# A change to a kernel

A Trainium2 kernel in raw Bass. Each change is traced through the code before it is run; then its result is given, and at the end why.

## The kernel

This version passes the check below. Parts that the changes do not touch are left out, as marked.

~~~python
from contextlib import ExitStack
import concourse.bass as bass
from concourse import mybir
P = 128
F32 = mybir.dt.float32
BF16 = mybir.dt.bfloat16
I32 = mybir.dt.int32
I16 = mybir.dt.int16
ALU = mybir.AluOpType
ACT = mybir.ActivationFunctionType
X = mybir.AxisListType.X
BIG = 1.0e30
# ... lines 13 to 15 left out
SLOPE = 0.2
def graph_layers(nc, x, xT, src, dst, etype, w0, w1, W, WT, attn_src, attn_dst, out):
    N, D = x.shape
    E = src.shape[0]
    R = W.shape[0]
    H, HD = attn_src.shape
    DC = D // P
    NT = -(-N // P) + 1
    NP_ = NT * P
    ET = -(-E // P)
    TAIL = E - (ET - 1) * P
    CHUNKS = 16
    LEN = -(-(ET + NT - 2) // CHUNKS)
    STEPS = CHUNKS * LEN
    BLK = -(-STEPS // P)
    KP = BLK * P
    FULL = (ET - 1) // P
    REST = (ET - 1) - FULL * P
    RH = R * H
    SCAN = LEN * P
    NACC = 4
    assert P == CHUNKS * H and  D == H * HD
    def dram(name, shape, dt):
        return nc.dram_tensor(name, shape, dt, kind="Internal").ap()
    edge_rows_d = dram("edge_rows_d", [KP, 4 * P], F32)
# ... lines 41 to 48 stand in the diff
    carry_d = dram("carry_d", [P, 2], F32)
    with ExitStack() as ctx:
        def sb(name, shape, dt):
            return ctx.enter_context(nc.sbuf_tensor(name, shape, dt))
        def sem(name):
            return ctx.enter_context(nc.semaphore(name))
        nodes = sb("nodes", [P, NT * D], F32)
        region = sb("region", [P, 2 * DC * NP_], F32)
        ZW = STEPS * H
        edge_z = sb("edge_z", [P, ZW], F32)
        dst_t = sb("dst_t", [P, KP], F32)
        type_t = sb("type_t", [P, KP], F32)
        local_t = sb("local_t", [P, KP], F32)
        idx_t = sb("idx_t", [P, KP], I32)
        mask_t = sb("mask_t", [P, KP], F32)
        ident = sb("ident", [P, P], F32)
        iota_row = sb("iota_row", [P, P], F32)
        before = sb("before", [P, P], BF16)
        part = sb("part", [P, 1], F32)
        minus_half = sb("minus_half", [P, 1], F32)
        iota8 = sb("iota8", [P, R], F32)
        idx_slot = sb("idx_slot", [P, 16], I32)
        ps = ctx.enter_context(nc.psum_tensor("ps", [P, 8, 512], F32))
        HALF = DC * NP_
        assert D * NT <= HALF
        def view(base, at, *shape):
            n = 1
            for s in shape:
                n *= s
            v = base[:, at:at + n]
            names = "abcd"[:len(shape)]
            if len(shape) > 1:
                v = v.rearrange(f"p ({' '.join(names)}) -> p {' '.join(names)}",
                                **{k: s for k, s in zip(names, shape)})
            return v
# ... lines 84 to 128 left out
        xs = [view(edge_z, o + DC * P * h, DC, P) for h in range(2)]; o += 2 * DC * P
        sums = [sb("sums0", [P, 4, D], F32)]
        zeros = sums[0][:, :, :].rearrange("p u n -> p (u n)")[:, 0:NZ]
        sums.append(view(edge_z, o, 4, D)); o += 4 * D
        eqj = view(edge_z, o, 2 * P).bitcast(BF16).rearrange("p (u e) -> p u e", u=4); o += 2 * P
        assert o <= ZW
        row16 = [sb(f"row16_{h}", [P, 4, P], I16) for h in range(2)]
        dup = sb("dup", [P, 8], F32)
        dup2 = sb("dup2", [P, 8], F32)
        o = 2 * KP + 2 * DC * D
        parts = [view(edge_z, o + NACC * D * h, NACC, D) for h in range(1)]; o += NACC * D
        parts.append(sums[0])
        o2 = 2 * KP + 2 * DC * D + 512 + 512 + 1024 + 2 * DC * P
# ... lines 142 to 148 stand in the diff
        veps = [sb(f"veps{h}", [P, 1], F32) for h in range(2)]
        agg2 = [sb(f"agg2_{h}", [P, 2], F32) for h in range(2)]
        rstd = [sb(f"rstd{h}", [P, 1], F32) for h in range(2)]
# ... lines 152 to 158 stand in the diff
        bsel = view(region, o, 4, H); o += 4 * H
# ... lines 160 to 167 stand in the diff
        keep = view(region, o, SCAN + 1); o += SCAN + 1
        d_row = view(region, o, P + 1); o += P + 1
        s_row = view(region, o, P); o += P
        run = view(region, o, P); o += P
# ... lines 172 to 175 left out
        d_prev = view(region, o, 1); o += 1
        d_next = view(region, o, 1); o += 1
        k_first = view(region, o, 2); o += 2
        ends = view(region, o, 4); o += 4
# ... lines 180 to 185 stand in the diff
        AW = D + H
        o = 0
        acc = view(region, o, NT * AW); o += NT * AW
        h_slot = view(region, o, 16, D); o += 16 * D
# ... lines 190 to 192 left out
        w_col = view(region, o, 16, H); o += P
        den = [view(region, o + 2 * H * h, 2, H) for h in range(2)]; o += 4 * H
        res = [view(region, o + D * h, D) for h in range(2)]; o += 2 * D
        fin = [view(region, o + D * h, D) for h in range(2)]; o += 2 * D
        assert o <= 2 * HALF
# ... lines 198 to 206 stand in the diff
            den_made rden_made res_made sum_made fstats_made fstats_seen faggr_made fveps_made frstd_made
            fin_made""".split()
# ... lines 209 to 223 stand in the diff
        stored = [sem(f"stored{h}") for h in range(2)]
        h_stored = [sem(f"h_stored{q}") for q in range(4)]
        scattered = [[sem(f"scattered{h}{u}") for u in range(4)] for h in range(2)]
        gath = [sem(f"gath{k}") for k in range(16)]
        block = ctx.enter_context(nc.Block())
        ds = bass.ds
        NQ = STEPS // 4
        ITN = NT // 2
        ITS = LEN
        assert NT % 2 == 0 and NT < ITS
        SU = {}
        def rows_left(eng, h, times):
            if isinstance(times, int) and times <= 0:
                return
            for u in range(4):
                eng.wait_ge(scattered[h][u], 16 * times)
        def read_tiles(eng, at, n):
# ... lines 241 to 246 stand in the diff
            def do(ins):
                n[0] += 1
                ins.then_inc(setup, 1)
                v.wait_ge(setup, n[0])
# ... lines 251 to 253 left out
            v.memset(xT_sb[:, :, N:NP_], 0.0).then_inc(pads_set, 1)
# ... lines 255 to 257 left out
            do(v.tensor_copy(part[:, :], pt_i))
            do(v.tensor_copy(iota8[:, :], it_i[:, 0:R]))
# ... lines 260 to 267 left out
            for b in range(BLK):
                last = v.tensor_scalar(kf[:, b:b + 1], kh[:, 2:3], float(P // CHUNKS * b), None, ALU.add)
            do(last)
            v.wait_ge(edges_in, 16 * 9)
            for a in range(3):
                last = v.tensor_copy(rows_f[:, :, a * P:(a + 1) * P], rows_i[:, a, :, :])
# ... lines 274 to 279 left out
            for b in range(BLK):
                last = v.tensor_scalar(cf[:, b:b + 1], cf[:, b:b + 1], part[:, 0:1], float(P * b), ALU.add, ALU.add)
# ... lines 282 to 299 left out
            for c in range(DC):
                for a in range(2):
                    last = v.tensor_scalar(blk[:, c, a * H + 4 * c:a * H + 4 * c + 4], hsel[:, 0:4],
# ... lines 303 to 306 left out
            for b in range(BLK):
                last = v.tensor_scalar(step_local[:, b, :], step_f[:, b, 0:P], j128[:, b:b + 1], None, ALU.subtract)
# ... lines 309 to 327 left out
            for c in range(DC):
                v.tensor_copy(wab[:, c, 0:RH].rearrange("p (r h) -> p r h", r=R), wps[:, c, :, 0, :])
                last = v.tensor_copy(wab[:, c, RH:2 * RH].rearrange("p (h r) -> p r h", r=R), wps[:, c, :, 1, :])
# ... lines 331 to 338 left out
            def match_sources(it):
                for q in range(4):
# ... lines 341 to 345 left out
                    for u in range(4):
                        last = v.tensor_scalar(eq[h][:, u, :], row16[h][:, u, :], src_t[:, ds(k + u, 1)],
                                               None, ALU.is_equal)
                    last.then_inc(onehots, 1)
                    v.wait_ge(onehots, g + 1)
                    for u in range(4):
                        last = v.tensor_tensor_reduce(out=eqj[:, u, :], in0=eq[h][:, u, :], in1=before[:, :], scale=1.0,
                                                      scalar=0.0, op0=ALU.mult, op1=ALU.add,
                                                      accum_out=dup[:, 4 * h + u:4 * h + u + 1])
                    last.then_inc(eq_used, 1)
                    v.wait_ge(eq_used, g + 3)
                    v.scalar_tensor_tensor(out=dup2[:, 4 * h:4 * h + 4], in0=dup[:, 4 * h:4 * h + 4], scalar=1.0,
                                           in1=trash_t[:, ds(k, 4)], op0=ALU.min,
                                           op1=ALU.mult).then_inc(dup_scaled, 1)
                    v.wait_ge(dup_scaled, g + 1)
                    rows_left(v, h, 2 * it + q // 2 - 1)
                    v.tensor_tensor(idx_slot[:, 4 * q:4 * q + 4], dup2[:, 4 * h:4 * h + 4],
                                    src_t[:, ds(k, 4)], ALU.add).then_inc(slots_ready, 1)
            match_sources(0)
            with v.Fori(1, ITS) as it:
                match_sources(it)
            v.wait_ge(sums_copied, NQ + 2)
            v.wait_ge(x_in, 32)
            for h in range(2):
# ... lines 370 to 379 stand in the diff
                    v.tensor_tensor(tmp[h], ps[:, h, 0:D], tmp[h], ALU.add).then_inc(x0_used, 1)
                for h in range(2):
                    v.wait_ge(x0_used, 2 * it + h + 3)
                    v.scalar_tensor_tensor(out=tmp[h], in0=tmp[h], scalar=0.0, in1=nodes[:, ds((2 * it + h) * D, D)],
                                           op0=ALU.max, op1=ALU.add).then_inc(relu_made, 1)
                for h in range(2):
                    v.wait_ge(relu_made, 2 * it + h + 1)
                    v.bn_stats(stats[h][:, :], tmp[h]).then_inc(stats_made, 1)
                for h in range(2):
                    v.wait_ge(stats_made, 2 * it + h + 1)
                    v.sem_inc(stats_seen, 1)
                    v.bn_aggr(agg2[h][:, :], stats[h][:, :]).then_inc(aggr_made, 1)
                for h in range(2):
                    v.wait_ge(aggr_made, 2 * it + h + 1)
                    v.tensor_scalar(veps[h][:, :], agg2[h][:, 1:2], LN_EPS, None, ALU.add).then_inc(veps_made, 1)
                for h in range(2):
                    v.wait_ge(rstd_made, 2 * it + h + 1)
                    v.wait_ge(xt_ps, 2 * it + h + 1)
# ... lines 398 to 404 stand in the diff
            v.memset(lmax, 0.0).then_inc(keep_made, 1)
            v.wait_ge(first_turned, 1)
            v.tensor_copy(d_first, ps[:, 5, 0:1])
            v.tensor_copy(d_row[:, 0:1], ps[:, 5, 0:1]).then_inc(first_out, 1)
# ... lines 409 to 461 stand in the diff
            v.tensor_tensor(k_first[:, 0:1], d_first, d_prev, ALU.is_equal)
            v.tensor_tensor(k_first[:, 1:2], d_row[:, 0:1], d_next, ALU.is_equal).then_inc(ends_made, 1)
            v.wait_ge(ends_made, 2)
# ... lines 465 to 468 left out
            v.tensor_tensor(ends[:, 1:2], lead[:, P - 1:P], k_first[:, 0:1], ALU.mult)
            v.tensor_tensor(ends[:, 3:4], lead[:, P - 1:P], k_first[:, 1:2], ALU.mult).then_inc(ends_made, 1)
            v.memset(cres[0:H, 0, 0:1], 0.0)
            v.memset(cres[0:H, 1, CHUNKS:CHUNKS + 1], 0.0)
            v.wait_ge(ends_io, 32)
            v.tensor_tensor_scan(cres[0:H, 0, 1:CHUNKS + 1], crow[0:H, :, 1], crow[0:H, :, 0], 0.0, ALU.mult, ALU.max)
            v.tensor_tensor_scan(cres[0:H, 1, 0:CHUNKS][:, ::-1], crow[0:H, :, 3][:, ::-1], crow[0:H, :, 2][:, ::-1],
                                 0.0, ALU.mult, ALU.max).then_inc(ends_made, 1)
            v.wait_ge(carry_io, 48)
            v.tensor_tensor_scan(fwd, keep[:, 0:SCAN], s_T, carry[:, 0:1], ALU.mult, ALU.max).then_inc(shifted, 1)
            v.wait_ge(shifted, 1)
            v.tensor_tensor_scan(fwd[:, ::-1], keep[:, 1:SCAN + 1][:, ::-1], fwd[:, ::-1], carry[:, 1:2],
                                 ALU.mult, ALU.max).then_inc(shifted, 1)
            v.wait_ge(shifted, 2)
            v.tensor_tensor(s_T, s_T, fwd, ALU.subtract).then_inc(shifted, 1)
# ... lines 484 to 486 left out
            def add_sums(g, tile):
                for u in range(4):
                    v.wait_ge(segs, 4 * g + u + 9)
                    v.wait_ge(added, 4 * g + u + 4)
                    v.tensor_tensor(acc[:, ds(tile[u] * AW, AW)], ps[:, u, 0:AW], acc[:, ds(tile[u] * AW, AW)],
                                    ALU.add).then_inc(added, 1)
            def weigh(it, q):
# ... lines 494 to 498 left out
                for u in range(4):
                    v.wait_ge(gath[4 * q + u], 16 * (ITS + it + 1))
# ... lines 501 to 551 left out
        def _(sp):
# ... lines 553 to 577 left out
            sp.dma_start(step_rows_d.rearrange("(b p) a e -> p b a e", p=P), step16).then_inc(steps_stored, 16)
# ... lines 579 to 581 left out
            def source_rows(it):
                for q in range(4):
                    sp.wait_ge(eq_used, 4 * it + q + 1)
                    sp.dma_start(row16[q % 2][:, :, :],
                                 step_rows_d[ds(16 * it + 4 * q, 4), 0, :].partition_broadcast(P)).then_inc(row_in[q % 2], 16)
            source_rows(0)
            sp.wait_ge(setup, SU["end"])
# ... lines 589 to 594 left out
            with sp.Fori(1, ITS) as it:
                source_rows(it)
            for h in range(2):
                rows_left(sp, h, 2 * ITS)
            with sp.Fori(0, ITN) as it:
                for h in range(2):
# ... lines 601 to 638 stand in the diff
            sp.wait_ge(ends_made, 3)
            sp.dma_start(ends_d, ends).then_inc(ends_io, 16)
            sp.wait_ge(ends_io, 16)
            sp.dma_start(crow[0:H, :, :], ends_d.rearrange("(c h) f -> h c f", h=H)).then_inc(ends_io, 16)
            sp.wait_ge(ends_made, 4)
            for a in range(2):
                sp.dma_start(carry_d.rearrange("(c h) f -> h f c", h=H)[:, a, :],
                             cres[0:H, a, a:a + CHUNKS], allow_slow_non_contiguous=True).then_inc(carry_io, 16)
            sp.wait_ge(carry_io, 32)
            sp.dma_start(carry, carry_d).then_inc(carry_io, 16)
            with sp.Fori(0, (NT - 2) // 2) as it:
                for h in range(2):
                    sp.wait_ge(fin_made, 2 * it + h + 3)
                    sp.dma_start(out[ds((2 * it + h) * P, P), :], fin[h]).then_inc(stored[h], 16)
            sp.wait_ge(fin_made, NT - 2 + 3)
            sp.dma_start(out[(NT - 2) * P:N, :], fin[0][0:N - (NT - 2) * P, :]).then_inc(stored[0], 16)
            sp.wait_ge(stored[0], 16 * ((NT - 2) // 2 + 2))
            sp.wait_ge(stored[1], 16 * ((NT - 2) // 2 + 1))
        @block.gpsimd
        def _(g):
# ... lines 659 to 668 left out
            def scatter(it):
                for q in range(4):
# ... lines 671 to 673 left out
                    for u in range(4):
                        if not isinstance(it, int) or q:
                            g.wait_ge(scattered[1 - h][u], 16 * (2 * it + (q + 1) // 2))
                        g.sem_inc(pool_turns, 1)
                        g.indirect_dma_start(sums_d[u],
                                             bass.IndirectOffsetOnAxis(ap=idx_slot[:, 4 * q + u:4 * q + u + 1], axis=0),
                                             sums[h][:, u, :], None, bounds_check=node_bound, oob_is_err=True,
                                             compute_op=ALU.add).then_inc(scattered[h][u], 16)
            g.wait_ge(zeroed, 16 * NACC)
            scatter(0)
            with g.Fori(1, ITS) as it:
                scatter(it)
# ... lines 686 to 699 stand in the diff
                    g.sem_inc(pool_turns, 1)
                    for u in range(4):
                        k = 4 * q + u
                        g.indirect_dma_start(a_slot[:, k, :], None, a_rows,
                                             bass.IndirectOffsetOnAxis(ap=idx_slot[:, k:k + 1], axis=0),
                                             bounds_check=row_bound, oob_is_err=True).then_inc(gath[k], 16)
            for q in range(4):
                g.wait_ge(h_stored[q], 16 * (NT + 1))
# ... lines 708 to 714 stand in the diff
                        g.indirect_dma_start(h_slot[:, k, :], None, h_rows,
                                             bass.IndirectOffsetOnAxis(ap=idx_slot[:, k:k + 1], axis=0),
                                             bounds_check=row_bound, oob_is_err=True).then_inc(gath[k], 16)
            with g.Fori(0, ITN) as it:
# ... lines 719 to 722 left out
        def _(a):
# ... lines 724 to 726 left out
            a.sem_inc(y_done, 2)
            with a.Fori(0, ITN) as it:
                for h in range(2):
                    a.wait_ge(y_ps, 2 * it + h + 1)
                    a.copy(xs0[h], xT_sb[:, :, ds((2 * it + h) * P, P)]).then_inc(y_x, 1)
                for h in range(2):
                    a.wait_ge(y_ps, 2 * it + h + 3)
                    a.copy(y_sb[:, ds((2 * it + h) * D, D)], ps[:, h, 0:D]).then_inc(y_done, 1)
            for b in range(BLK):
# ... lines 736 to 740 left out
                a.copy(src_t[:, cols], bank[:, P:2 * P]).then_inc(tables_out, 1)
            a.sem_inc(counts_copied, 2)
            a.sem_inc(sums_copied, 2)
            def copy_sums(it, q):
# ... lines 745 to 747 left out
                a.copy(sums[h][:, :, :],
                       ps[:, 2 + 2 * h:4 + 2 * h, :].rearrange("p b (u n) -> p (b u) n", u=2)).then_inc(sums_copied, 1)
            def evacuate(it):
                for q in range(4):
                    a.wait_ge(counts_made, 4 * it + q + 3)
                    a.wait_ge(sums_made, 4 * it + q + 1)
                    a.copy(counts[q % 2], ps[:, q % 2, :].rearrange("p (u e) -> p u e", u=4)).then_inc(counts_copied, 1)
# ... lines 755 to 757 left out
            a.wait_ge(zeroed, 16 * NACC)
            evacuate(0)
            with a.Fori(1, ITS) as it:
                evacuate(it)
            for h in range(2):
                rows_left(a, h, 2 * ITS)
# ... lines 764 to 811 stand in the diff
            def exponentials(it):
                a.activation(e_row, s_T[:, ds(it * P, P)], ACT.Exp).then_inc(exps, 1)
# ... lines 814 to 821 stand in the diff
                    if q == 0:
                        a.wait_ge(w_ready, it + 1)
                    a.copy(msg[:, 4 * (q % 2):4 * (q % 2) + 4, D:AW], w_col[:, 4 * q:4 * q + 4, :]).then_inc(w_placed, 1)
                    if more and q == 0:
                        exponentials(it + 1)
                    if more:
                        a.wait_ge(msgs, 4 * it + q + 1)
                        indices(it + 1, q)
# ... lines 830 to 832 left out
            for q in range(4):
                indices(0, q)
# ... lines 835 to 840 left out
        def _(t):
            t.wait_ge(setup, SU["firsts"])
            for b in range(BLK):
                mm = t.matmul(ps[:, 4 + b // 4, (b % 4) * P:(b % 4) * P + P], lhsT=cf[:, b:b + 1].to_broadcast([P, P]),
# ... lines 845 to 848 left out
            for fc in range(DC):
                for r in range(R):
                    for c in range(DC):
                        mm = t.matmul(ps[:, 6, fc * 2 * RH + r * 2 * H:fc * 2 * RH + (r + 1) * 2 * H],
# ... lines 853 to 856 left out
            with t.Fori(0, ITN) as it:
                for h in range(2):
                    t.wait_ge(y_x, 2 * it + h + 1)
                    t.wait_ge(y_done, 2 * it + h + 1)
                    for c in range(DC):
                        mm = t.matmul(ps[:, h, 0:D], lhsT=xs0[h][:, c, :], rhs=w1_sb[:, c, :],
# ... lines 863 to 866 left out
            for b in range(BLK):
# ... lines 868 to 870 left out
                for n in range(5):
                    s = step_f[:, b, n * P:(n + 1) * P] if n < 4 else step_local[:, b, :]
                    mm = t.transpose(ps[:, 2 * (b % 2) + n // 4, (n % 4) * P:(n % 4) * P + P], s, ident[:, :])
# ... lines 874 to 879 left out
            def sum_rows(it, q, tile):
# ... lines 881 to 883 left out
                for u in range(4):
                    mm = t.matmul(ps[:, 2 + 2 * h + u // 2, (u % 2) * D:(u % 2) * D + D], lhsT=counts[h][:, u, :],
                                  rhs=y_sb[:, ds(tile[4 * q + u] * D, D)], start=True, stop=True)
                mm.then_inc(sums_made, 1)
            with t.Fori(0, ITS) as it:
                tile = read_tiles(t, 16 * it, 16)
                for q in range(4):
# ... lines 891 to 893 left out
                    for u in range(4):
                        mm = t.matmul(ps[:, h, u * P:(u + 1) * P], lhsT=onehot[h][:, u, :], rhs=eq[h][:, u, :],
                                      start=True, stop=True)
                    mm.then_inc(counts_made, 1)
                    if q:
                        sum_rows(it, q - 1, tile)
                sum_rows(it, 3, tile)
            t.wait_ge(sums_copied, NQ + 2)
# ... lines 902 to 908 stand in the diff
                    for c in range(DC):
# ... lines 910 to 917 stand in the diff
                for h in range(2):
                    t.wait_ge(xts_made, 2 * it + h + 1)
                    t.wait_ge(ab_copied, 2 * it + h + 1)
                    for c in range(DC):
# ... lines 922 to 960 stand in the diff
                if not isinstance(it, int):
                    t.wait_ge(w_ready, it)
                t.transpose(ps[:, 4, 0:P], e_row, ident[:, :]).then_inc(w_turned, 1)
            def sum_edges(it, more):
                for q in range(4):
                    t.wait_ge(w_placed, 4 * it + q + 1)
                    t.wait_ge(msgs, 4 * it + q + 1)
                    for u in range(4):
                        k = 4 * (q % 2) + u
                        t.wait_ge(added, 16 * it + 4 * q + u + 1)
                        t.matmul(ps[:, u, 0:AW], lhsT=sel[:, k, :], rhs=msg[:, k, :],
# ... lines 972 to 999 left out
~~~

## The check

Each version is built for the chip and then run in the instruction-level simulator with its race detector on. The run must end, and the outputs must be finite and agree with the reference within bounds. A version can fail by a data race, a semaphore race, a deadlock, NaN or inf, wrong values, a read of memory that it has not written, or a refusal by the build. The simulator fills memory that was never written with NaN and refuses most reads of bytes that still belong to an earlier tile.

## Change 1, to the kernel above

~~~diff
--- before.py
+++ after.py
@@ -41,8 +41,7 @@
     step_rows_d = dram("step_rows_d", [KP, 2, P], I16)
     step_tile_d = dram("step_tile_d", [KP], I32)
     sums_d = [dram(f"sums_d{u}", [NP_, D], F32) for u in range(NACC)]
-    ab_d = dram("ab_d", [NP_, RH], F32)
-    b_d = dram("b_d", [NP_, RH], F32)
+    a_d = dram("a_d", [NP_, RH], F32)
     h_d = dram("h_d", [NP_, R * D], F32)
     x1T_d = dram("x1T_d", [NP_, DC * P], F32)
     ends_d = dram("ends_d", [P, 4], F32)
@@ -142,7 +141,7 @@
         o = o2
         xn = [view(edge_z, o + D * h, D) for h in range(2)]; o += 2 * D
         xts = [view(edge_z, 0 + DC * P * h, DC, P) for h in range(2)]
-        ab_s = [view(edge_z, 2 * DC * P + 2 * RH * h, 2 * RH) for h in range(2)]
+        a_out = [view(edge_z, 2 * DC * P + RH * h, RH) for h in range(2)]
         assert o <= ZW
         tmp = [view(edge_z, KP + D * h, D) for h in range(2)]
         stats = [sb(f"stats{h}", [P, 6], F32) for h in range(2)]
@@ -152,7 +151,6 @@
         o = 0
         wT_sb = view(region, o, DC, R * D); o += DC * R * D
         h_out = view(region, o, 4, 512); o += 2048
-        b_sb = view(region, o, NT * RH); o += NT * RH
         st = [view(region, o + 4 * P * h, 4, P) for h in range(2)]; o += 8 * P
         prod = view(region, o, 4, H, R); o += 4 * RH
         tmask = view(region, o, 4, R); o += 4 * R
@@ -160,8 +158,8 @@
         zt = view(region, o, 4, H); o += 4 * H
         zl = view(region, o, 4, H); o += 4 * H
         a_slot = view(region, o, 16, H); o += 16 * H
-        x1s = view(region, o, DC, P); o += DC * P
-        zblock = view(region, o, 16, H); o += P
+        x1s = [view(region, o + DC * P * h, DC, P) for h in range(2)]; o += 2 * DC * P
+        zblock = [view(region, o + P * h, 16, H) for h in range(2)]; o += 2 * P
         dblock = view(region, o, CHUNKS, H); o += P
         assert o <= HALF
         o = HALF
@@ -180,6 +178,7 @@
         carry = view(region, o, 2); o += 2
         crow = view(region, o, CHUNKS, 4); o += 4 * CHUNKS
         cres = view(region, o, 2, CHUNKS + 1); o += 2 * (CHUNKS + 1)
+        b_sb = view(region, o, NT * RH); o += NT * RH
         assert o <= 2 * HALF
         fwd = view(region, 0, SCAN)
         s_T = view(edge_z, 0, SCAN)
@@ -198,9 +197,9 @@
         names = """pads_set edges_in weights_in iotas setup rows_stored firsts_made step_rows steps_stored
             tables_ps tables_out local_out wab_ps x_in xT_in nodes_padded y_x y_ps y_done zeroed
             onehots eq_used dup_scaled slots_ready counts_made counts_copied sums_made sums_copied
-            pooled parts_used x0_x x0_ps x0_used relu_made stats_made stats_seen aggr_made veps_made rstd_made
+            halves_made pooled parts_used x0_x x0_ps x0_used relu_made stats_made stats_seen aggr_made veps_made rstd_made
             xn_made x1_kept xt_ps xts_made ab_ps ab_copied
-            tabs_in idx_ready x1s_in h_made h_copied st_built mask_made b_made prod_made bsel_made z_made
+            tabs_in idx_ready h_made h_copied st_built mask_made b_made prod_made bsel_made z_made
             z_sloped scored dblock_made turned block_out keep_made run_made lead_made led_made lmax_made
             blocks_done first_turned first_out ends_made borders_in ends_io carry_io shifted
             exps w_turned w_ready w_placed acc_zero pool_turns msgs segs added
@@ -209,15 +208,16 @@
         (pads_set, edges_in, weights_in, iotas, setup, rows_stored, firsts_made, step_rows, steps_stored,
          tables_ps, tables_out, local_out, wab_ps, x_in, xT_in, nodes_padded, y_x, y_ps, y_done, zeroed,
          onehots, eq_used, dup_scaled, slots_ready, counts_made, counts_copied, sums_made, sums_copied,
-         pooled, parts_used, x0_x, x0_ps, x0_used, relu_made, stats_made, stats_seen, aggr_made, veps_made, rstd_made,
+         halves_made, pooled, parts_used, x0_x, x0_ps, x0_used, relu_made, stats_made, stats_seen, aggr_made, veps_made, rstd_made,
          xn_made, x1_kept, xt_ps, xts_made, ab_ps, ab_copied,
-         tabs_in, idx_ready, x1s_in, h_made, h_copied, st_built, mask_made, b_made, prod_made, bsel_made, z_made,
+         tabs_in, idx_ready, h_made, h_copied, st_built, mask_made, b_made, prod_made, bsel_made, z_made,
          z_sloped, scored, dblock_made, turned, block_out, keep_made, run_made, lead_made, led_made, lmax_made,
          blocks_done, first_turned, first_out, ends_made, borders_in, ends_io, carry_io, shifted,
          exps, w_turned, w_ready, w_placed, acc_zero, pool_turns, msgs, segs, added,
          den_made, rden_made, res_made, sum_made, fstats_made, fstats_seen, faggr_made, fveps_made, frstd_made,
          fin_made) = [sem(n) for n in names]
         row_in = [sem(f"row_in{h}") for h in range(2)]
+        x1s_in = [sem(f"x1s_in{h}") for h in range(2)]
         drow_in = [sem(f"drow_in{h}") for h in range(2)]
         parts_in = [sem(f"parts_in{h}") for h in range(2)]
         node_out = [sem(f"node_out{h}") for h in range(2)]
@@ -241,6 +241,12 @@
             regs = [eng.alloc_register(f"tile{k}_{nc.next_id()}") for k in range(n)]
             eng.load(regs, tile_row[0:1, ds(at, n)])
             return [eng.snap(r, min_val=0, max_val=NT - 1) for r in regs]
+        def in_pairs(eng, first, end, body):
+            with eng.Fori(0, (end - first) // 2) as i:
+                for n in range(first, first + 2):
+                    body(2 * i + n, n % 2, i + n // 2)
+            if (end - first) % 2:
+                body(end - 1, (end - 1) % 2, (end - 1) // 2)
         @block.vector
         def _(v):
             n = [0]
@@ -370,10 +376,16 @@
                 rows_left(v, h, 2 * ITS)
             v.sem_inc(parts_used, 2)
             v.sem_inc(x0_used, 2)
+            v.sem_inc(xn_made, 2)
             with v.Fori(0, ITN) as it:
                 for h in range(2):
+                    v.wait_ge(parts_in[h], 16 * NACC * (it + 1))
+                    v.wait_ge(xn_made, 2 * it + h + 1)
+                    v.tensor_tensor(tmp[h], parts[h][:, 0, :], parts[h][:, 1, :], ALU.add).then_inc(halves_made, 1)
+                for h in range(2):
+                    v.wait_ge(halves_made, 2 * it + h + 1)
                     v.wait_ge(pooled, 2 * it + h + 1)
-                    v.tensor_tensor(tmp[h], parts[h][:, 0, :], parts[h][:, 1, :], ALU.add).then_inc(parts_used, 1)
+                    v.tensor_tensor(tmp[h], tmp[h], parts[h][:, 2, :], ALU.add).then_inc(parts_used, 1)
                 for h in range(2):
                     v.wait_ge(x0_ps, 2 * it + h + 3)
                     v.wait_ge(parts_used, 2 * it + h + 3)
@@ -398,7 +410,7 @@
                     v.wait_ge(x1_kept, 2 * it + h + 1)
                     v.tensor_scalar(xn[h], tmp[h], agg2[h][:, 0:1], rstd[h][:, 0:1], ALU.subtract,
                                     ALU.mult).then_inc(xn_made, 1)
-            v.wait_ge(tabs_in, 32)
+            v.wait_ge(tabs_in, 16)
             v.wait_ge(x1_kept, NT + 2)
             v.memset(run, 0.0)
             v.memset(lead, 1.0)
@@ -409,53 +421,66 @@
             v.sem_inc(st_built, 2)
             v.sem_inc(scored, 4)
             v.sem_inc(blocks_done, 1)
-            def score(it):
-                for q in range(4):
-                    g, h, k = 4 * it + q, q % 2, 16 * it + 4 * q
-                    v.wait_ge(drow_in[h], 16 * (2 * it + q // 2 + 1))
-                    v.wait_ge(b_made, g + 1)
-                    for u in range(4):
-                        last = v.tensor_scalar(st[h][:, u, :], row16[h][:, u, :], part[:, 0:1], None, ALU.is_equal)
-                    last.then_inc(st_built, 1)
-                    v.tensor_tensor(tmask, type_t[:, ds(k, 4)].unsqueeze(2).to_broadcast([P, 4, R]),
-                                    iota8[:, :].unsqueeze(1).to_broadcast([P, 4, R]), ALU.is_equal).then_inc(mask_made, 1)
-                    v.wait_ge(mask_made, g + 1)
-                    v.wait_ge(b_made, g + 3)
-                    v.tensor_tensor(prod, ps[:, h, 0:4 * RH].rearrange("p (u h r) -> p u h r", u=4, h=H),
-                                    tmask.unsqueeze(2).to_broadcast([P, 4, H, R]), ALU.mult).then_inc(prod_made, 1)
-                    v.wait_ge(prod_made, g + 1)
-                    v.tensor_reduce(bsel, prod, X, ALU.add).then_inc(bsel_made, 1)
-                    v.wait_ge(bsel_made, g + 1)
-                    for u in range(4):
-                        v.wait_ge(gath[4 * q + u], 16 * (it + 1))
-                    v.tensor_tensor(zt, a_slot[:, 4 * q:4 * q + 4, :], bsel, ALU.add).then_inc(z_made, 1)
-                    v.wait_ge(z_made, g + 1)
-                    v.scalar_tensor_tensor(out=zl, in0=zt, scalar=SLOPE, in1=zt, op0=ALU.mult,
-                                           op1=ALU.max).then_inc(z_sloped, 1)
-                    v.wait_ge(z_sloped, g + 1)
-                    v.tensor_tensor(zblock[:, 4 * q:4 * q + 4, :], zl,
-                                    mask_t[:, ds(k, 4)].unsqueeze(2).to_broadcast([P, 4, H]),
-                                    ALU.add).then_inc(scored, 1)
-                at = ds(it * P, P)
-                v.wait_ge(block_out, it + 1)
+            def compare(b, q):
+                h = q % 2
+                v.wait_ge(drow_in[h], 16 * (2 * b + q // 2 + 1))
+                v.wait_ge(b_made, 4 * b + q + 1)
+                for u in range(4):
+                    last = v.tensor_scalar(st[h][:, u, :], row16[h][:, u, :], part[:, 0:1], None, ALU.is_equal)
+                last.then_inc(st_built, 1)
+            def score(b, par, q):
+                g, h, k = 4 * b + q, q % 2, 16 * b + 4 * q
+                v.tensor_tensor(tmask, type_t[:, ds(k, 4)].unsqueeze(2).to_broadcast([P, 4, R]),
+                                iota8[:, :].unsqueeze(1).to_broadcast([P, 4, R]), ALU.is_equal).then_inc(mask_made, 1)
+                v.wait_ge(mask_made, g + 1)
+                v.wait_ge(b_made, g + 3)
+                v.tensor_tensor(prod, ps[:, h, 0:4 * RH].rearrange("p (u h r) -> p u h r", u=4, h=H),
+                                tmask.unsqueeze(2).to_broadcast([P, 4, H, R]), ALU.mult).then_inc(prod_made, 1)
+                v.wait_ge(prod_made, g + 1)
+                v.tensor_reduce(bsel, prod, X, ALU.add).then_inc(bsel_made, 1)
+                v.wait_ge(bsel_made, g + 1)
+                for u in range(4):
+                    v.wait_ge(gath[4 * q + u], 16 * (b + 1))
+                v.tensor_tensor(zt, a_slot[:, 4 * q:4 * q + 4, :], bsel, ALU.add).then_inc(z_made, 1)
+                v.wait_ge(z_made, g + 1)
+                v.scalar_tensor_tensor(out=zl, in0=zt, scalar=SLOPE, in1=zt, op0=ALU.mult,
+                                       op1=ALU.max).then_inc(z_sloped, 1)
+                v.wait_ge(z_sloped, g + 1)
+                if q == 0:
+                    v.wait_ge(turned, b + 1)
+                v.tensor_tensor(zblock[par][:, 4 * q:4 * q + 4, :], zl,
+                                mask_t[:, ds(k, 4)].unsqueeze(2).to_broadcast([P, 4, H]),
+                                ALU.add).then_inc(scored, 1)
+            def scan_block(b):
+                at = ds(b * P, P)
+                v.wait_ge(block_out, b + 2)
                 v.tensor_tensor(keep[:, at], d_row[:, 1:P + 1], d_row[:, 0:P], ALU.is_equal).then_inc(keep_made, 1)
-                v.wait_ge(keep_made, it + 2)
+                v.wait_ge(keep_made, b + 2)
                 v.tensor_tensor_scan(run, keep[:, at], s_row, run[:, P - 1:P], ALU.mult, ALU.max).then_inc(run_made, 1)
                 v.tensor_tensor_scan(lead, keep[:, at], keep[:, at], lead[:, P - 1:P], ALU.mult,
                                      ALU.mult).then_inc(lead_made, 1)
                 v.tensor_copy(d_row[:, 0:1], d_row[:, P:P + 1])
-                v.wait_ge(lead_made, it + 1)
+                v.wait_ge(lead_made, b + 1)
                 v.tensor_tensor(led, lead, s_row, ALU.mult).then_inc(led_made, 1)
-                v.wait_ge(led_made, it + 1)
+                v.wait_ge(led_made, b + 1)
                 v.tensor_reduce(lmax[:, 1:2], led, X, ALU.max).then_inc(lmax_made, 1)
-                v.wait_ge(lmax_made, it + 1)
+                v.wait_ge(lmax_made, b + 1)
+                v.wait_ge(run_made, b + 1)
                 v.tensor_tensor(lmax[:, 0:1], lmax[:, 0:1], lmax[:, 1:2], ALU.max).then_inc(blocks_done, 1)
-                v.wait_ge(run_made, it + 1)
+            def score_block(b, par, turn):
+                for q in range(4):
+                    compare(b + (q + 1) // 4, (q + 1) % 4)
+                    score(b, par, q)
+                    if q == 1 and not (isinstance(b, int) and b == 0):
+                        scan_block(b - 1)
+                        v.wait_ge(blocks_done, b + 1)
             v.wait_ge(keep_made, 1)
             v.wait_ge(first_out, 1)
-            with v.Fori(0, ITS) as it:
-                score(it)
-                v.wait_ge(blocks_done, it + 2)
+            compare(0, 0)
+            score_block(0, 0, 0)
+            in_pairs(v, 1, ITS, score_block)
+            scan_block(ITS - 1)
+            v.wait_ge(blocks_done, ITS + 1)
             v.memset(d_prev, -1.0)
             v.memset(d_next, -1.0).then_inc(ends_made, 1)
             v.wait_ge(borders_in, 32)
@@ -601,38 +626,24 @@
                     sp.wait_ge(parts_used, 2 * it + h + 1)
                     for u in range(NACC):
                         sp.dma_start(parts[h][:, u, :], sums_d[u][ds((2 * it + h) * P, P), :]).then_inc(parts_in[h], 16)
-                for h in range(2):
-                    sp.wait_ge(ab_copied, 2 * it + h + 3)
-                    rows = ds((2 * it + h) * P, P)
-                    sp.dma_start(x1T_d[rows, :], xts[h].rearrange("p c n -> p (c n)")).then_inc(node_out[h], 16)
-                    sp.dma_start(ab_d[rows, :], ab_s[h][:, 0:RH]).then_inc(node_out[h], 16)
-                    sp.dma_start(b_d[rows, :], ab_s[h][:, RH:2 * RH]).then_inc(node_out[h], 16)
+            sp.wait_ge(ab_copied, NT + 2)
             for h in range(2):
-                sp.wait_ge(node_out[h], 48 * (ITN + 1))
+                sp.wait_ge(node_out[h], 32 * (ITN + 1))
             sp.dma_start(wT_sb, WT.rearrange("(c p) n -> p c n", p=P)).then_inc(tabs_in, 16)
-            sp.dma_start(b_sb.rearrange("p (t n) -> p t n", n=RH),
-                         b_d.rearrange("(t p) n -> p t n", p=P)).then_inc(tabs_in, 16)
-            for q in range(4):
-                sp.sem_inc(h_stored[q], 16)
-            def store_h(it, q):
-                sp.wait_ge(h_copied, 4 * it + q + 3)
-                sp.dma_start(h_d[ds(it * P, P), 512 * q:512 * q + 512], h_out[:, q, :]).then_inc(h_stored[q], 16)
-            def destination_rows(it, with_h):
-                if with_h:
-                    sp.wait_ge(h_made, 4 * it + 4)
-                    sp.dma_start(x1s.rearrange("p c n -> p (c n)"), x1T_d[ds(it * P, P), :]).then_inc(x1s_in, 16)
-                for q in range(4):
-                    sp.wait_ge(st_built, 4 * it + q + 1)
-                    sp.dma_start(row16[q % 2][:, :, :],
-                                 step_rows_d[ds(16 * it + 4 * q, 4), 1, :].partition_broadcast(P)).then_inc(drow_in[q % 2], 16)
-                    if with_h and q:
-                        store_h(it, q - 1)
-                if with_h:
-                    store_h(it, 3)
-            with sp.Fori(0, NT) as it:
-                destination_rows(it, True)
-            with sp.Fori(NT, ITS) as it:
-                destination_rows(it, False)
+            def destinations(g, h):
+                sp.wait_ge(st_built, g + 1)
+                sp.dma_start(row16[h][:, :, :],
+                             step_rows_d[ds(4 * g, 4), 1, :].partition_broadcast(P)).then_inc(drow_in[h], 16)
+            def with_node_tile(b, par, turn):
+                sp.wait_ge(h_made, 4 * b + 4)
+                sp.dma_start(x1s[par].rearrange("p c n -> p (c n)"), x1T_d[ds(b * P, P), :]).then_inc(x1s_in[par], 16)
+                for q in range(4):
+                    destinations(4 * b + q, q % 2)
+            in_pairs(sp, 0, NT, with_node_tile)
+            with sp.Fori(NT, ITS) as b:
+                for q in range(4):
+                    destinations(4 * b + q, q % 2)
+            destinations(NQ, 0)
             sp.wait_ge(ends_made, 1)
             sp.dma_start(d_prev[H:P, :], d_row[0:P - H, 0:1]).then_inc(borders_in, 16)
             sp.dma_start(d_next[0:P - H, :], d_first[H:P, :]).then_inc(borders_in, 16)
@@ -686,14 +697,13 @@
             with g.Fori(0, ITN) as it:
                 for h in range(2):
                     g.wait_ge(parts_in[h], 16 * NACC * (it + 1))
-                    g.tensor_tensor(parts[h][:, 0:2, :], parts[h][:, 0:2, :], parts[h][:, 2:4, :],
-                                    ALU.add).then_inc(pooled, 1)
+                    g.tensor_tensor(parts[h][:, 2, :], parts[h][:, 2, :], parts[h][:, 3, :], ALU.add).then_inc(pooled, 1)
                 for h in range(2):
                     g.wait_ge(veps_made, 2 * it + h + 1)
                     g.tensor_tensor(rstd[h][:, :], veps[h][:, :], minus_half[:, :], ALU.pow).then_inc(rstd_made, 1)
             for h in range(2):
-                g.wait_ge(node_out[h], 48 * (ITN + 1))
-            a_rows = ab_d.rearrange("n (r h) -> (n r) h", h=H)
+                g.wait_ge(node_out[h], 32 * (ITN + 1))
+            a_rows = a_d.rearrange("n (r h) -> (n r) h", h=H)
             with g.Fori(0, ITS) as it:
                 for q in range(4):
                     g.wait_ge(idx_ready, 4 * it + q + 1)
@@ -708,7 +718,7 @@
             h_rows = h_d.rearrange("n (r w) -> (n r) w", w=D)
             with g.Fori(0, ITS) as it:
                 for q in range(4):
-                    g.wait_ge(idx_ready, NQ + 4 * it + q + 1)
+                    g.wait_ge(idx_ready, NQ + 4 + 4 * it + q + 1)
                     g.sem_inc(pool_turns, 1)
                     for u in range(4):
                         k = 4 * q + u
@@ -764,48 +774,76 @@
             a.sem_inc(ab_copied, 2)
             a.sem_inc(x1_kept, 2)
             for h in range(2):
-                a.sem_inc(node_out[h], 48)
-            with a.Fori(0, ITN) as it:
+                a.sem_inc(node_out[h], 32)
+            def copy_x(it):
                 for h in range(2):
                     a.wait_ge(x0_ps, 2 * it + h + 1)
                     a.copy(xs[h], xT_sb[:, :, ds((2 * it + h) * P, P)]).then_inc(x0_x, 1)
-                for h in range(2):
-                    a.wait_ge(xn_made, 2 * it + h + 1)
+            def copy_nodes(it):
+                for h in range(2):
+                    a.wait_ge(xn_made, 2 * it + h + 3)
                     a.copy(nodes[:, ds((2 * it + h) * D, D)], xn[h]).then_inc(x1_kept, 1)
                 for h in range(2):
                     a.wait_ge(xt_ps, 2 * it + h + 3)
                     a.wait_ge(ab_ps, 2 * it + h + 1)
-                    a.wait_ge(node_out[h], 48 * (it + 1))
+                    a.wait_ge(node_out[h], 32 * (it + 1))
                     a.copy(xts[h], ps[:, 2 + h, 0:DC * P].rearrange("p (c n) -> p c n", c=DC)).then_inc(xts_made, 1)
                 for h in range(2):
+                    rows = ds((2 * it + h) * P, P)
+                    a.wait_ge(xts_made, 2 * it + h + 1)
+                    a.dma_start(x1T_d[rows, :], xts[h].rearrange("p c n -> p (c n)")).then_inc(node_out[h], 16)
                     a.wait_ge(ab_ps, 2 * it + h + 3)
-                    a.copy(ab_s[h], ps[:, 4 + h, 0:2 * RH]).then_inc(ab_copied, 1)
+                    a.copy(b_sb[:, ds((2 * it + h) * RH, RH)], ps[:, 4 + h, RH:2 * RH])
+                    a.copy(a_out[h], ps[:, 4 + h, 0:RH]).then_inc(ab_copied, 1)
+                for h in range(2):
+                    a.wait_ge(ab_copied, 2 * it + h + 3)
+                    a.dma_start(a_d[ds((2 * it + h) * P, P), :], a_out[h]).then_inc(node_out[h], 16)
+            copy_x(0)
+            with a.Fori(0, ITN - 1) as it:
+                copy_x(it + 1)
+                copy_nodes(it)
+            copy_nodes(ITN - 1)
             for h in range(2):
-                a.wait_ge(node_out[h], 48 * (ITN + 1))
-            a.wait_ge(tabs_in, 32)
+                a.wait_ge(node_out[h], 32 * (ITN + 1))
+            a.wait_ge(tabs_in, 16)
             a.sem_inc(h_copied, 2)
-            a.copy(dblock, dst_t[:, 0:CHUNKS].unsqueeze(2).to_broadcast([P, CHUNKS, H])).then_inc(dblock_made, 1)
-            a.wait_ge(first_turned, 1)
-            def tables_of_iteration(it, with_h):
-                for q in range(4):
-                    a.wait_ge(scored, 4 * it + q + 1)
-                    a.copy(idx_slot[:, 4 * q:4 * q + 4], idx_t[:, ds(16 * it + 4 * q, 4)]).then_inc(idx_ready, 1)
-                    if q == 0:
-                        a.copy(dblock, dst_t[:, ds(16 * it, CHUNKS)].unsqueeze(2)
-                               .to_broadcast([P, CHUNKS, H])).then_inc(dblock_made, 1)
-                    if with_h:
-                        a.wait_ge(h_made, 4 * it + q + 5)
-                        a.wait_ge(h_stored[q], 16 * (it + 1))
-                        a.copy(h_out[:, q, :], ps[:, 2 + q % 2, :]).then_inc(h_copied, 1)
-                a.wait_ge(turned, it + 1)
-                a.wait_ge(blocks_done, it + 1)
+            a.sem_inc(block_out, 1)
+            for q in range(4):
+                a.sem_inc(h_stored[q], 16)
+            def indices(it, q):
+                a.copy(idx_slot[:, 4 * q:4 * q + 4], idx_t[:, ds(16 * it + 4 * q, 4)]).then_inc(idx_ready, 1)
+            def destinations(b):
+                a.copy(dblock, dst_t[:, ds(b * CHUNKS, CHUNKS)].unsqueeze(2)
+                       .to_broadcast([P, CHUNKS, H])).then_inc(dblock_made, 1)
+            def copy_block(b):
+                a.wait_ge(turned, b + 3)
+                a.wait_ge(blocks_done, b + 1)
                 a.copy(s_row, ps[:, 4, 0:P])
                 a.copy(d_row[:, 1:P + 1], ps[:, 4, P:2 * P])
-                a.copy(s_T[:, ds(it * P, P)], ps[:, 4, 0:P]).then_inc(block_out, 1)
-            with a.Fori(0, NT) as it:
-                tables_of_iteration(it, True)
-            with a.Fori(NT, ITS) as it:
-                tables_of_iteration(it, False)
+                a.copy(s_T[:, ds(b * P, P)], ps[:, 4, 0:P]).then_inc(block_out, 1)
+            for q in range(4):
+                indices(0, q)
+            destinations(0)
+            a.wait_ge(first_out, 1)
+            def copy_tables(b, with_h):
+                for q in range(4):
+                    if with_h:
+                        a.wait_ge(h_made, 4 * b + q + 9)
+                        a.wait_ge(h_stored[q], 16 * (b + 1))
+                        a.copy(h_out[:, q, :], ps[:, 2 + q % 2, :]).then_inc(h_copied, 1)
+                        a.wait_ge(h_copied, 4 * b + q + 3)
+                        a.dma_start(h_d[ds(b * P, P), 512 * q:512 * q + 512], h_out[:, q, :]).then_inc(h_stored[q], 16)
+                    if q == 0 and not (isinstance(b, int) and b == 0):
+                        copy_block(b - 1)
+                        destinations(b)
+                    a.wait_ge(scored, 4 * b + q + 5)
+                    indices(b + 1, q)
+            copy_tables(0, True)
+            with a.Fori(1, NT) as b:
+                copy_tables(b, True)
+            with a.Fori(NT, ITS) as b:
+                copy_tables(b, False)
+            copy_block(ITS - 1)
             for q in range(4):
                 a.wait_ge(h_stored[q], 16 * (NT + 1))
             a.wait_ge(shifted, 3)
@@ -814,8 +852,6 @@
             def weights(it):
                 a.wait_ge(w_turned, it + 1)
                 a.copy(w_col.rearrange("p k h -> p (k h)"), ps[:, 4, 0:P]).then_inc(w_ready, 1)
-            def indices(it, q):
-                a.copy(idx_slot[:, 4 * q:4 * q + 4], idx_t[:, ds(16 * it + 4 * q, 4)]).then_inc(idx_ready, 1)
             def weights_and_indices(it, more):
                 for q in range(4):
                     a.wait_ge(segs, 16 * it + 4 * q + 4)
@@ -902,7 +938,7 @@
             t.sem_inc(x0_ps, 2)
             t.sem_inc(xt_ps, 2)
             t.sem_inc(ab_ps, 2)
-            with t.Fori(0, ITN) as it:
+            def first_product(it):
                 for h in range(2):
                     t.wait_ge(x0_x, 2 * it + h + 1)
                     t.wait_ge(x0_used, 2 * it + h + 1)
@@ -910,8 +946,9 @@
                         mm = t.matmul(ps[:, h, 0:D], lhsT=xs[h][:, c, :], rhs=w0_sb[:, c, :],
                                       start=(c == 0), stop=(c == DC - 1))
                     mm.then_inc(x0_ps, 1)
-                for h in range(2):
-                    t.wait_ge(xn_made, 2 * it + h + 1)
+            def node_products(it):
+                for h in range(2):
+                    t.wait_ge(xn_made, 2 * it + h + 3)
                     for c in range(DC):
                         mm = t.transpose(ps[:, 2 + h, c * P:(c + 1) * P], xn[h][:, c * P:(c + 1) * P], ident[:, :])
                     mm.then_inc(xt_ps, 1)
@@ -922,39 +959,53 @@
                         mm = t.matmul(ps[:, 4 + h, 0:2 * RH], lhsT=xts[h][:, c, :], rhs=wab[:, c, :],
                                       start=(c == 0), stop=(c == DC - 1))
                     mm.then_inc(ab_ps, 1)
-            def tables_of_iteration(it, with_h):
-                tile = read_tiles(t, 16 * it, 16)
-                for q in range(4):
-                    if with_h:
-                        if q == 0:
-                            t.wait_ge(x1s_in, 16 * (it + 1))
-                        t.wait_ge(h_copied, 4 * it + q + 1)
-                        for c in range(DC):
-                            mm = t.matmul(ps[:, 2 + q % 2, :], lhsT=x1s[:, c, :], rhs=wT_sb[:, c, 512 * q:512 * q + 512],
-                                          start=(c == 0), stop=(c == DC - 1))
-                        mm.then_inc(h_made, 1)
-                    t.wait_ge(st_built, 4 * it + q + 3)
-                    t.wait_ge(scored, 4 * it + q + 3)
-                    for u in range(4):
-                        mm = t.matmul(ps[:, q % 2, u * RH:(u + 1) * RH], lhsT=st[q % 2][:, u, :],
-                                      rhs=b_sb[:, ds(tile[4 * q + u] * RH, RH)], start=True, stop=True)
-                    mm.then_inc(b_made, 1)
-                t.wait_ge(scored, 4 * it + 8)
-                t.wait_ge(dblock_made, it + 2)
-                t.wait_ge(blocks_done, it + 1)
-                t.transpose(ps[:, 4, 0:P], zblock.rearrange("p k h -> p (k h)"), ident[:, :])
-                t.transpose(ps[:, 4, P:2 * P], dblock.rearrange("p c h -> p (c h)"), ident[:, :]).then_inc(turned, 1)
-            t.wait_ge(tabs_in, 32)
+            first_product(0)
+            with t.Fori(0, ITN - 1) as it:
+                first_product(it + 1)
+                node_products(it)
+            node_products(ITN - 1)
+            t.wait_ge(tabs_in, 16)
             t.wait_ge(ab_copied, NT + 2)
             t.wait_ge(dblock_made, 1)
             t.transpose(ps[:, 5, 0:P], dblock.rearrange("p c h -> p (c h)"), ident[:, :]).then_inc(first_turned, 1)
             t.wait_ge(first_out, 1)
             t.sem_inc(b_made, 2)
-            t.sem_inc(h_made, 4)
-            with t.Fori(0, NT) as it:
-                tables_of_iteration(it, True)
-            with t.Fori(NT, ITS) as it:
-                tables_of_iteration(it, False)
+            t.sem_inc(h_made, 8)
+            t.sem_inc(turned, 2)
+            def turn(b, par):
+                t.wait_ge(scored, 4 * b + 8)
+                t.wait_ge(dblock_made, b + 1)
+                t.wait_ge(block_out, b + 1)
+                t.transpose(ps[:, 4, 0:P], zblock[par].rearrange("p k h -> p (k h)"), ident[:, :])
+                t.transpose(ps[:, 4, P:2 * P], dblock.rearrange("p c h -> p (c h)"), ident[:, :]).then_inc(turned, 1)
+            def destination_scores(g, h, tile):
+                t.wait_ge(st_built, g + 3)
+                t.wait_ge(scored, g + 3)
+                for u in range(4):
+                    mm = t.matmul(ps[:, h, u * RH:(u + 1) * RH], lhsT=st[h][:, u, :],
+                                  rhs=b_sb[:, ds(tile[u] * RH, RH)], start=True, stop=True)
+                mm.then_inc(b_made, 1)
+            def tables(b, par, turns, with_h, last=False):
+                tile = read_tiles(t, 16 * b + 4, 12 if last else 16)
+                for q in range(4):
+                    if q == 0 and not (isinstance(b, int) and b == 0):
+                        turn(b - 1, 1 - par)
+                    if not (last and q == 3):
+                        destination_scores(4 * b + q + 1, (q + 1) % 2, tile[4 * q:4 * q + 4])
+                    if with_h:
+                        if q == 0:
+                            t.wait_ge(x1s_in[par], 16 * (turns + 1))
+                        t.wait_ge(h_copied, 4 * b + q + 1)
+                        for c in range(DC):
+                            mm = t.matmul(ps[:, 2 + q % 2, :], lhsT=x1s[par][:, c, :],
+                                          rhs=wT_sb[:, c, 512 * q:512 * q + 512], start=(c == 0), stop=(c == DC - 1))
+                        mm.then_inc(h_made, 1)
+            destination_scores(0, 0, read_tiles(t, 0, 4))
+            tables(0, 0, 0, True)
+            in_pairs(t, 1, NT, lambda b, par, turns: tables(b, par, turns, True))
+            in_pairs(t, NT, ITS - 1, lambda b, par, turns: tables(b, par, turns, False))
+            tables(ITS - 1, (ITS - 1) % 2, 0, False, last=True)
+            turn(ITS - 1, (ITS - 1) % 2)
             t.sem_inc(segs, 8)
             def turn_weights(it):
                 t.wait_ge(exps, it + 1)
~~~

### Trace

1. The diff, hunk by hunk.
 - DRAM: `ab_d`, `b_d` become `a_d` [NP_, RH].
 - edge_z: `ab_s` (2·RH each) becomes `a_out` (RH each).
 - region, lower half: `b_sb` leaves, while `x1s` and `zblock` become pairs. Upper half: `b_sb` is placed after `cres`.
 - Semaphores: `halves_made` is new, and `x1s_in` becomes a pair.
 - `in_pairs` is a new helper.
 - Vector: the parts sum is split with Pool; `xn_made` starts at 2; `compare`, `score` and `scan_block` are pipelined.
 - SP: node stores go, h stores go, and `destinations` runs one group ahead.
 - Pool: smaller sum, `node_out` 32, and `idx_ready` offset NQ+4.
 - ScalarE: `copy_x` runs one ahead; ScalarE issues the stores; `copy_tables` is rewritten.
 - TensorE: first product one ahead; `turn` delayed one block; `b_made` one group ahead.

2. `in_pairs` indices. For first=1, i=0: n=1 gives body(1, 1, 0), n=2 gives body(2, 0, 1). i=1 gives body(3,1,1), body(4,0,2). So par = b%2 and turns = b//2. For first=0: (0,0,0), (1,1,0). For first=NT (even): n=NT gives 2i+NT, par 0, turns i+NT/2. The odd tail gives body(end-1, (end-1)%2, ...). `tables` uses `1 - par` for b-1, which matches.

3. TensorE trip ranges: tables(0), then 1..NT-1, NT..ITS-2, then ITS-1 with last. NT<ITS, so the last block is distinct. `read_tiles(16b+4, 16)` covers groups 4b+1..4b+4; the last covers 12. Group 0 is read separately. b_made totals 2+4·ITS.

4. Parts sum. Vector adds parts 0 and 1 into `tmp[h]` after `parts_in`; Pool adds parts 2 and 3 into slot 2; Vector then adds slot 2 after `pooled`. Does SP overwrite parts early? SP waits `parts_used` 2it+h+1, incremented by the second Vector add, which follows `halves_made`. `tmp[h]` of the last trip was read by the xn op; the wait `xn_made` 2it+h+1 with start 2 requires at it=1, h=0: 3, i.e. the xn of trip 0 h=0. `x1_kept` style waits shift: copy_nodes waits `xn_made` 2it+h+3, and node_products likewise. Consistent. `parts_used` begins at 2, and the next op waits 2it+h+3.

5. First-product pipelining. `copy_x(it+1)` waits `x0_ps` 2(it+1)+h+1 = 2it+h+3, met by first_product(it) h. `first_product(it+1)` waits `x0_used` 2it+h+3 with start 2: first use in trip it. The x0_used wait of the Vector line `2 * it + h + 3` is satisfied by tmp add in trip it. PSUM bank h is rewritten by first_product(it+1) only after that add. TensorE order: fp(it+1) then node_products(it); neither needs a later one. ScalarE: copy_x(it+1) needs x0_ps from trip it, already issued. Closed, no cycle. `xn` rewriting waits `x1_kept` and `xt_ps` at 2it+h+1.

6. The xts path. ScalarE copies xts after `node_out[h]` ≥ 32(it+1), start 32, two DMAs per trip. a_out is rewritten after the same wait, since the copy follows it in order. The dma of x1T waits `xts_made`; that of a_d waits `ab_copied` 2it+h+3 with start 2, the a_out copy. Is the b_sb copy complete at ab_copied? It precedes on strict-FIFO ScalarE but carries no increment. TensorE waits `ab_copied` NT+2. ScalarE completes in order; the passing `s_row`/`d_row` copies rely on the same: they have no increment and Vector reads them after `block_out`. The race detector accepts this form there (run reads s_row).

7. `b_sb` placement. The upper half starts at HALF. What else lives in region early? `xT_sb` and, by lines left out, other early views. xT_sb has size DC·NP_ = HALF, as does each half. Which half? The region is 2·DC·NP_; `nodes` is separate. During the node phase `copy_x` still reads `xT_sb`, and now ScalarE writes `b_sb` in the same phase. Previously b_sb was loaded by DMA after `node_out`. If xT_sb is in the upper half, copy_nodes(0) writes b_sb over columns that a later copy_x still reads. Evidence: `wT_sb` at lower offset 0 is loaded only after nodes are done; `keep`, `run`, `lead` at the upper half are written after `x1_kept` NT+2. y_sb of size NT·D needs `assert D * NT <= HALF`, so y_sb occupies one half and xT_sb the other. y_sb is dead after the sums (`sums_copied` waited before). The deliberate move of b_sb from lower to upper half suggests the upper is y_sb's and the lower xT's, but the definition is in left-out lines.

8. WAR over y_sb, if so: b_sb is written by ScalarE after ab_ps, which follows TensorE's sums in order. w0_sb, wab and similar placements are also left out.

9. `a_out` at 2·DC·P in edge_z: inside the old ab_s extent. Closed.

10. Vector's compare runs one group ahead. Start: st_built 2, b_made 2, scored 4, turned 2, block_out 1, blocks_done 1. compare(0,0) waits `drow_in[0]` 16 and b_made 1. Then compare(b,q+1) with g'=4b+q+1 waits b_made g'+1; st[h'] last read by group g'-2, which makes b_made 2+(g'-1)=g'+1. Good. `drow_in` 16·(2b+q//2+1): group 2b+q//2 on h; good. SP's destinations(g) waits `st_built` g+1: start 2, so group g-2 compared gives 2+(g-1)=g+1. Good. After the last block, compare(ITS,0) is called, needing destinations(NQ, 0): it reads `step_rows_d[ds(4*NQ,4),1]`, i.e. rows STEPS..STEPS+3. step_rows_d has KP rows, KP=BLK·128≥STEPS=16·LEN.

11. Is STEPS+4 ≤ KP? BLK=ceil(16·LEN/128). If LEN is a multiple of 8, KP=STEPS and the access is out of bounds; otherwise KP ≥ STEPS+16. E is not printed. Likewise `indices(b+1, q)` at b=ITS-1 reads idx_t columns up to STEPS+15, inside KP only when LEN%8≠0. The passing code already read `idx_t[:, ds(16 * it + 4 * q, 4)]` only for its own `it`, but `dst_t[:, ds(16*it...)]` likewise. The rows in KP beyond STEPS are written, since all BLK·P rows are stored by `step_rows_d.rearrange("(b p)...")`.

12. `idx_ready`. Start 4 by indices(0,q), then 4 per block, so ITS·4+4 = NQ+4 in the tables phase. Later `for q: indices(0,q)` gives NQ+4+q+1. Pool's second phase waits NQ+4+4it+q+1. Good. idx_slot overwrite: indices(b+1,q) waits `scored` 4b+q+5, met once group 4b+q is scored, after its gather.

13. turn(b): waits `scored` 4b+8 (all of b), `dblock_made` b+1, `block_out` b+1. ScalarE destinations(b) follows copy_block(b-1) that waits `turned` b+2, i.e. turn(b-1) done. copy_block(b-1): turned (b-1)+3, blocks_done b. blocks_done starts 1; scan_block(b-2) gives b. scan_block(b) waits block_out b+2. block_out start 1, so copy_block(b) gives b+2. Good. zblock[par] write at q=0 waits turned b+1: turn(b-2) gives 2+b-1. Good.

14. Deadlock trial, block 1. TensorE turn(0) needs scored 8: Vector's score(0,·,3) first needs compare(1,0) with b_made 5, and score's b_made g+3=6, which is group 3, issued in tables(0) q=2. tables(0) q=3 issues group 4, needing st_built 7 (compare(1,0)) and scored 7 (group 2). Fine. tables(0) h matmuls: h_copied from 2; q=2 waits 3, from ScalarE copy q=0, h_made 9 with start 8. ScalarE q=0 then waits scored 5, from Vector group 0, needing gathers on idx_ready 1. Fine. ScalarE b=1 q=0: h copy needs h_made 13 (start 8, 5th product): TensorE tables(1) q=0 after turn(0). Then copy_block(0), turned 3. Vector block 1 q=1 scan_block(0) waits block_out 2. h product q+2 against ScalarE held on scored q+5: the product needs `h_copied` 4b+q+3, ScalarE's copy q, which stands ahead of that wait in `copy_tables`. Closed.

15. x1s: SP waits h_made 4b+4 with start 8: block b-2's products done gives 8+4(b-1)=4b+4. Good. h_made reset of bank 2+q%2: h_copied 4b+q+1. x1s_in[par] 16(turns+1). Good. PSUM bank 4/5: ab_ps copies end by ab_copied; banks differ by 4,5. first_out gates bank 5.

16. `lead`, `lmax`, `led` in scan_block: `blocks_done` waited b+1 after scan(b-1); end wait ITS+1. SP's final waits and `x1T_d` reads: SP waits node_out 32(ITN+1). b_sb's `run_made` wait stands before blocks_done. `d_row` copy follows run scans and precedes lead_made's reader.

17. Weighing. All counts close. The riskiest new accesses are b_sb written during the node phase, bounded by unseen region layout, and rows STEPS..STEPS+3, in bounds unless LEN%8=0. No printed line breaks either. The forecast is a pass.

Verdict before the run: it passes the check (chance of passing: 66 in 100).

### Result

The version failed with a data race.

~~~text
RaceCondition: Single-core race (core 0)
WRITE(region) without proper synchronization with prior op READ(region) that updates h_stored0 to 816, but this WRITE only waited on h_stored0 >= 800. The prior op is SDMA packets on HWDGE queue of Activation (qActDynamicHW) engines 0,1,2,3,4,5,6,7,8,9,10,11,12,13,14,15 (#296 on engine 0).
Prior Instruction I-2882 : ACT DMACopy out=[dt.float32@h_d_set:R[Activation_tmp_2880][[2048, 128], [1, 512]], R64[Activation_bcreg1_lo:Activation_bcreg1_hi]] in=[dt.float32@region_set+4096:[[25600, 128], [1, 512]], R64[Activation_bcreg1_lo:Activation_bcreg1_hi]] queue=qActDynamicHW mode=Copy oob_is_err=True cce_op=AluOpType.bypass single_packet=False ant_dge_precooked=True  update:S[h_stored0]+=16
Current Instruction I-1124 : DVE TensorScalarPtr wait:S[carry_io]>=48 out=[dt.float32@region_set:[[25600, 128], [1, 7040]]] in=[dt.float32@region_set+12800:[[25600, 128], [1, 7040]], dt.float32@region_set+20493:[[25600, 128], [1, 1]], dt.float32@edge_z_set:[[7040, 128], [1, 7040]]] op0=AluOpType.mult reverse0=False op1=AluOpType.max reverse1=False apply_transpose=False is_tensor_scalar_addr=False is_scalar_tensor_tensor=True is_tensor_tensor_scan=True negate_second_output=False  update:S[shifted]++1
~~~

## Trying a fix

The Activation queue's store from `h_out` reads `region` from column 4096 and brings `h_stored0` to 816; the Vector scan into `fwd` writes columns 0 to 7039 knowing only 800. With NT = 50, `copy_tables` at b = 49 waits 16 * 50 = 800 and then issues its stores. ScalarE's waits for 816 stand after `copy_block(ITS - 1)`, whose `block_out` is the last thing Vector takes from it. Before the change SP issued these stores, and its later DMAs on the same queue ordered their reads before the scan. The line `a.dma_start(h_d...` in `copy_tables` lost that order. The scan needs completion of all four stores, since `h_out` ends at 6144. A wait by Vector itself covers exactly this reuse and leaves `copy_block` undelayed.

~~~diff
--- before.py
+++ after.py
@@ -500,4 +500,6 @@
             v.tensor_tensor_scan(cres[0:H, 1, 0:CHUNKS][:, ::-1], crow[0:H, :, 3][:, ::-1], crow[0:H, :, 2][:, ::-1],
                                  0.0, ALU.mult, ALU.max).then_inc(ends_made, 1)
+            for q in range(4):
+                v.wait_ge(h_stored[q], 16 * (NT + 1))
             v.wait_ge(carry_io, 48)
             v.tensor_tensor_scan(fwd, keep[:, 0:SCAN], s_T, carry[:, 0:1], ALU.mult, ALU.max).then_inc(shifted, 1)
~~~

Each `h_stored[q]` starts at 16 and gains 16 per node tile, so 16 * (NT + 1) is its final value and no later increment can race. The stores are issued before block NT and depend on nothing after the scan, so no deadlock arises. The node stores that also changed queue are already waited for through `node_out`. What remains is a later race in the aggregation phase, where `b_sb` in the upper half is reused; its readers finish before `scored`, which makes this unlikely. Chance of passing: 88 in 100.

The patched version passed the check.

The pass confirms that the missing wait was the only fault the check meets; the patched version was not run on a chip. The patch cures it: the four waits order Vector's first write over `h_out` after the stores' reads, and give up none of the change. ScalarE's waits for `16 * (NT + 1)`, moved ahead of `copy_block(ITS - 1)`, would likely reach Vector through `block_out` as well, but that was not tried.

## Why change 1 failed

The deciding rule, from the Trainium skill's DMA page, is that only the full completion count shows that a DMA is done. Before the change, within each ring of SP's queue, the write of the later `sp.dma_start(carry, carry_d)` came after the store's read, and Vector waited for that load. On a chip the effect of the missing wait is unclear: five blocks and several DMAs lie between, but no printed wait orders the pair, and a late read would store scan values as h.

The trace in hindsight. No step visited the overlap. Step 1 lists "h stores go" and "ScalarE issues the stores", yet no later step asked who reuses `h_out` after the last store. Step 17's "All counts close" therefore rested on a missing check.

Step 14 also miscounts: in tables(1) at q=2, group 7 waits for `scored` 10 (group 5), not 9 (group 4). Vector scores group 5 before `scan_block(0)`. Group 7 also waits for `st_built` 10, that is for `compare(1, 3)`, which Vector runs only after `scan_block(0)`; so TensorE's q=2 does not proceed while that scan waits. No deadlock follows, because `copy_block(0)` needs only turn(0), `blocks_done` 1 and ScalarE's own earlier work, and none of these needs group 7. Step 16 ties the `run_made` wait to `b_sb`, but that wait in `scan_block` is for the scan into `run`; `b_sb` has no part in it.

Step 11's open question closes with the message: SCAN is 7040, so LEN is 55, STEPS 880 and KP 896, and rows 880 to 883 are in bounds, as are the index columns up to 895. Step 7's doubt about `b_sb` is settled for the check: the patched version passes with `b_sb` where the change put it.

To carry over. When a DMA that reads a buffer moves to another issuing engine, look for the next writer of those bytes, including overlapping views, and check that this writer is still ordered after the DMA's reads: by the full count of the last DMA, waited for by the writer or by an engine that the writer then waits for, or by a later DMA in the same rings of the new queue whose completion the writer waits for. A later DMA of the old queue no longer gives that order.
